# A change to a kernel

A Trainium2 kernel in raw Bass. Each change is traced through the code before it is run; then its result is given, and at the end why.

## The inputs

The reference program's inputs, by name, type and shape:

~~~text
L0_attn_x: float32 [2, 1024, 128]
L0_attn_Wq: float32 [512, 128]
L0_attn_Wk: float32 [512, 128]
L0_attn_Wv: float32 [1024, 128]
L0_attn_Wa: float32 [1024, 128]
L0_attn_ba: float32 [1024]
L0_attn_Wb: float32 [8, 128]
L0_attn_bb: float32 [8]
L0_attn_Wg: float32 [1024, 128]
L0_attn_Wo: float32 [128, 1024]
L0_attn_qc_w: float32 [512, 1, 4]
L0_attn_qc_b: float32 [512]
L0_attn_kc_w: float32 [512, 1, 4]
L0_attn_kc_b: float32 [512]
L0_attn_vc_w: float32 [1024, 1, 4]
L0_attn_vc_b: float32 [1024]
L0_attn_ln_w: float32 [128]
L0_attn_ln_b: float32 [128]
L0_ffn_router_w: float32 [8, 128]
L0_ffn_w1: float32 [128, 1536]
L0_ffn_w2: float32 [1536, 128]
L1_attn_w_kv_down: float32 [128, 128]
L1_attn_w_kv_up: float32 [128, 2048]
L1_attn_w_q: float32 [128, 1024]
L1_attn_w_out: float32 [1024, 128]
L1_ffn_W_router: float32 [128, 8]
L1_ffn_b_router: float32 [8]
L1_ffn_W1: float32 [8, 128, 512]
L1_ffn_b1: float32 [8, 512]
L1_ffn_W2: float32 [8, 512, 128]
L1_ffn_b2: float32 [8, 128]
~~~

## The kernel

This version passes the check below. Parts that the changes do not touch are left out, as marked.

~~~python
from contextlib import ExitStack
import concourse.bass as bass
from concourse import mybir
F32 = mybir.dt.float32
BF16 = mybir.dt.bfloat16
I32, U32 = mybir.dt.int32, mybir.dt.uint32
ALU = mybir.AluOpType
ACT = mybir.ActivationFunctionType
AX = mybir.AxisListType
P = 128
B, T, C = 2, 1024, 128
NT = B * T // P
H, DK, DV, TAPS = 8, 64, 128, 4
G = H * DK // P
TS = 64
NS = T // TS
CH = 16
NC = TS // CH
BK = 4
NB = CH // BK
# ... lines 21 to 34 stand in the diff
    def __init__(self, engine, semaphore):
        self.engine, self.semaphore, self.count = engine, semaphore, 0
    def step(self, instruction):
        self.count += 1
        instruction.then_inc(self.semaphore, 1)
        self.engine.wait_ge(self.semaphore, self.count)
def stage_end(nc, sems):
    numbers = sorted(s.num for s in sems)
    first = [n for n in numbers if n - 1 not in numbers]
    last = [n for n in numbers if n + 1 not in numbers]
    for lo, hi in zip(first, last):
        nc.gpsimd.sem_clear(range(lo, hi + 1))
    nc.all_engine_barrier()
def make_constants(nc, pool, made, cst):
    ch = Chain(pool, made)
    select = nc.gpsimd.affine_select
    for name, value in (("ident", 1.0), ("centre", 1.0 / P - 1.0)):
        fill = 0.0 if name == "ident" else 1.0 / P
        ch.step(nc.gpsimd.memset(cst[name][:, :], value))
        ch.step(select(out=cst[name][:, :], in_=cst[name][:, :], pattern=[[-1, P]], compare_op=ALU.is_equal,
                       fill=fill, base=0, channel_multiplier=1))
    ch.step(nc.gpsimd.memset(cst["eps"][:, :], EPS))
    ch.step(nc.gpsimd.memset(cst["minus_half"][:, :], -0.5))
    ch.step(nc.gpsimd.memset(cst["mean_rows"][:, :], 1.0 / P))
# ... lines 59 to 61 left out
def make_masks(nc, ch, cst):
    select = nc.gpsimd.affine_select
    ch.step(nc.gpsimd.memset(cst["head_masks"][:, :, :], -1.0 / DK))
    for part in range(2):
        for i in range(NB):
            rows = slice(BK * H * i, BK * H * (i + 1))
            v = cst["head_masks"][rows, part, :].rearrange("p (i h s) -> p i h s", i=NB, h=H)
# ... lines 69 to 82 left out
        ch.step(select(out=v, in_=v, pattern=[[-2 * BK, G]], compare_op=ALU.is_ge, fill=0.0, base=0,
                       channel_multiplier=1))
        ch.step(select(out=v, in_=v, pattern=[[2 * BK, G]], compare_op=ALU.is_ge, fill=0.0, base=2 * BK - 1,
                       channel_multiplier=-1))
    ch.step(nc.gpsimd.memset(cst["above_diag"][:, :], 0.0))
    ch.step(select(out=cst["above_diag"][:, :], in_=cst["above_diag"][:, :], pattern=[[-1, P]],
                   compare_op=ALU.is_ge, fill=-1e30, base=0, channel_multiplier=1))
    ch.step(nc.gpsimd.memset(cst["lower"][:, :, :], 1.0))
    ch.step(select(out=cst["lower"][:, :, :], in_=cst["lower"][:, :, :], pattern=[[1, NE], [-1, NE]],
                   compare_op=ALU.is_gt, fill=0.0, base=0, channel_multiplier=0))
    ch.step(nc.gpsimd.memset(cst["ident16"][:, :], 1.0))
    ch.step(select(out=cst["ident16"][:, :], in_=cst["ident16"][:, :], pattern=[[-1, P]],
                   compare_op=ALU.is_equal, fill=0.0, base=0, channel_multiplier=1))
def delta_attention(nc, cst, ps, d, res):
    with ExitStack() as ctx:
        def sb(name, shape, dt=F32):
            return ctx.enter_context(nc.sbuf_tensor(name, shape, dt))
        def sem(name):
            return ctx.enter_context(nc.semaphore(name))
# ... lines 102 to 104 left out
        N = B * TS
        HALF = 4 * N
        PAD = LOOK + 1
        xT = sb("xT", [P, B, PAD + T])
        taps = sb("taps", [P, TAPS, 2 * G * P + H * DV])
        wa = sb("wa", [P, H * DV])
        wg = sb("wg", [P, H * DV])
        wb = sb("wb", [P, H])
        wo = sb("wo", [P, H, C])
# ... lines 114 to 116 left out
        ln_w = sb("ln_w", [P, 1])
        ln_b = sb("ln_b", [P, 1])
# ... lines 119 to 121 left out
        load_x, load_w, load_b, cst_made = sem("a_load_x"), sem("a_load_w"), sem("a_load_b"), sem("a_cst_made")
        load_wo, load_late = sem("a_load_wo"), sem("a_load_late")
        load_tap = [sem(f"a_load_tap{j}") for j in range(TAPS)]
        with ExitStack() as once:
            wraw = once.enter_context(nc.sbuf_tensor("wraw", [P, 2 * G * P + H * DV], F32))
            wtap = once.enter_context(nc.sbuf_tensor("wtap", [P, TAPS, 2 * G * P + H * DV], F32))
            with nc.Block() as block:
                @block.sync
                def _(sp):
                    for lo, hi, name in ((0, G * P, "WqT"), (G * P, 2 * G * P, "WkT"), (2 * G * P, 2 * G * P + H * DV, "WvT")):
                        sp.dma_start(wraw[:, lo:hi], d[name]).then_inc(load_x, 16)
                    for j in range(TAPS):
                        sp.dma_start(wtap[:, j, :], d["taps"][j, :].partition_broadcast(P)).then_inc(load_tap[j], 16)
# ... lines 135 to 137 left out
                    for b in range(B):
                        sp.dma_start(xT[:, b, PAD:PAD + T], d["xT"][:, b, :]).then_inc(load_w, 16)
# ... lines 140 to 142 left out
                    sp.dma_start(wo[:, :, :], d["WoT"]).then_inc(load_wo, 16)
# ... lines 144 to 183 left out
        gate = sb("gate", [P, H * N])
        cs = sb("cs", [P, H * N])
        sq = sb("sq", [P, H * N])
        NEAR = B * NBLK * 6
        PART = H * N // 4
        var_rows = sb("var_rows", [P, PART])
        rstd = sb("rstd", [P, H])
        rate_rows = sb("rate_rows", [H, N])
        rates_dram = nc.dram_tensor("rates_dram", (2, H, N), F32).ap()
        var_dram = nc.dram_tensor("var_dram", (2, 4, PART), F32).ap()
        rstd_dram = nc.dram_tensor("rstd_dram", (2, P, H), F32).ap()
        near_rows = sb("near_rows", [P, NEAR])
        near_dram = nc.dram_tensor("near_dram", (2, P, NEAR), F32).ap()
        names = ("ring_done ring_act ring_dve rates_stored near_stored var_stored var_in rstd_stored rates_in0 rates_in1 near_in0 near_in1 rstd_in near_done copied m_done scaled normed rstd_done gated "
                 "prepared d_done r_made diag_made kt_made k_kept ends_stored masks_made masks_chain")
        S = {n: sem("a_" + n) for n in names.split()}
        two = lambda n: [sem(f"a_{n}{b}") for b in range(B)]
# ... lines 201 to 203 left out
        decay_in = [[sem(f"a_decay_in{b}{k}") for k in range(DS)] for b in range(B)]
        dve_chain, pool_chain = sem("a_dve_chain"), sem("a_pool_chain")
        every = list(S.values()) + [dve_chain, pool_chain] + decay_in[0] + decay_in[1]
        for pair in (z_ready, w_ready, wt_ready, wt_kept, p_ready, s_ready, s_back, o_ready, o_kept):
            every += pair
        PRODUCTS = tuple(f"p{j}" for j in range(2 * NC))
        BY_DVE = ("wo",) + PRODUCTS
        BOTH = [["k0.0"], ["k0.1"], ["k1.0"], ["k1.1", "p0"],
                ["q0.0"], ["q0.1"], ["b", "a0"], ["n", "a1", "p1"],
                ["wo.0"], ["wo.1"], ["a2"], ["a3", "p2"],
                ["g0.0"], ["g0.1"], ["c0"], ["p3"],
                ["g1.0"], ["g1.1"], ["c1"], ["p4"],
                ["var", "q1.0"], ["q1.1"], ["v0.0"], ["v0.1", "p5"],
# ... lines 217 to 225 stand in the diff
        def bank(ring, f, item):
            return ps[:, BANKS[(ring.done(f, item) - 1) % len(BANKS)], :]
        def product_of(f, j):
            return NC * f + (j + 1) // 2, 1 - j % 2
        def pe_item(pe, ring, f, nx, name, at_next, at_last):
            item, _, half = name.partition(".")
            r = ring.done(f, item)
            out = bank(ring, f, item)
            if r > len(BANKS) and half != "1":
                vector, count = ring.kept(r - len(BANKS))
                pe.wait_ge(S["ring_dve" if vector else "ring_act"], count)
            kind, j = item[0], item[-1]
            if item == "var":
                vector, count = ring.kept(ring.done(f, "c1"))
                pe.wait_ge(S["ring_act"], count)
                for u in range(4):
                    mm = pe.matmul(out[32 * u:32 * u + 32, 0:PART], lhsT=cst["mean_rows"][:, :],
                                   rhs=sq[:, u * PART:(u + 1) * PART], start=True, stop=True, skip_group_check=True)
            elif kind == "p":
# ... lines 245 to 248 left out
                pe.matmul(out[:, 0:2 * P], lhsT=keys[:, 0:P], rhs=keys, start=True, stop=True, skip_group_check=True)
                mm = pe.transpose(out[:, 2 * P:3 * P], keys[:, 0:P], cst["ident"][:, :])
            elif item == "wo":
                pe.wait_ge(S["gated"], 2 * f + 2)
                for h in {"0": range(H // 2), "1": range(H // 2, H)}[half]:
                    mm = pe.matmul(out[:, 0:C], lhsT=cs[:, h * N:(h + 1) * N], rhs=wo[:, h, :], start=(h == 0), stop=(h == H - 1))
# ... lines 255 to 257 left out
            elif kind == "g":
                x = xT[:, :, columns(at_last):columns(at_last) + TS]
# ... lines 260 to 263 left out
            elif kind == "c":
                of = o[:, nx, :, :, :].rearrange("p h b t -> p (h b t)")
                mm = pe.matmul(out, lhsT=cst["centre"][:, :], rhs=of[:, int(j) * HALF:(int(j) + 1) * HALF], start=True, stop=True)
            elif item == "n":
                pe.wait_ge(S["near_done"], 3 * (f + 1))
                for g in range(G):
                    mm = pe.matmul(out[32 * g:32 * g + 32, 0:NEAR], lhsT=cst["head_sum"][:, :],
                                   rhs=near[:, g, :, :, :].rearrange("p b n e -> p (b n e)"), start=True, stop=True,
                                   skip_group_check=True)
# ... lines 273 to 275 left out
            else:
                for u in range(2) if half == "" else [int(half)]:
                    part = out[:, u * N:(u + 1) * N].rearrange("p (b t) -> p b t", b=B)
# ... lines 279 to 285 left out
                    else:
                        mm = pe.matmul(part, lhsT=wa[:, t * P:(t + 1) * P], rhs=xT[:, :, columns(at_next):columns(at_next) + TS], start=True, stop=True,
                                       skip_group_check=True)
            if half != "0":
                mm.then_inc(S["ring_done"], 1)
        def act_item(act, ring, f, nx, name):
# ... lines 292 to 296 left out
            if item in PRODUCTS:
# ... lines 298 to 301 left out
                nc.scalar.copy(kt[:, n % 2, :], out[:, 2 * P:3 * P]).then_inc(S["kt_made"], 1)
# ... lines 303 to 305 left out
            if item == "var":
                if f >= 1:
                    act.wait_ge(S["var_stored"], 16 * f)
# ... lines 309 to 317 left out
            elif item == "dt":
                if f >= 1:
                    act.wait_ge(S["ends_stored"], 16 * f)
                last_one = nc.scalar.copy(ends[:, :], out[0:HB * NC, 0:P])
            elif kind == "g":
                if j == "0":
                    act.wait_ge(S["gated"], 2 * f + 2)
                part = gate[:, int(j) * HALF:(int(j) + 1) * HALF]
                last_one = run(part, out, ACT.Tanh, scale=0.5)
            elif kind == "c":
                part = slice(int(j) * HALF, (int(j) + 1) * HALF)
                nc.scalar.copy(cs[:, part], out)
                last_one = run(sq[:, part], out, ACT.Square)
            else:
                if item == "k0" and f >= 1:
# ... lines 333 to 335 left out
                for u in range(2):
                    part = out[:, u * N:(u + 1) * N].rearrange("p (b t) -> p b t", b=B)
                    t = 2 * int(j) + u
                    if kind == "q":
                        last_one = run(qk[:, t, :, :], part, ACT.Silu, bias=conv_b[:, t:t + 1])
                    elif kind == "k":
                        last_one = run(qk[:, G + t, :, :], part, ACT.Silu, bias=conv_b[:, G + t:G + t + 1])
                    elif kind == "v":
                        last_one = run(vd[:, nx, t, :, :], part, ACT.Silu, bias=conv_b[:, 2 * G + t:2 * G + t + 1])
                    else:
                        run(th[:, t, :, :], part, ACT.Tanh, bias=bias_a[:, 1, t:t + 1], scale=0.5)
                        last_one = run(ex[:, t, :, :], part, ACT.Exp, bias=bias_a[:, 2, t:t + 1], scale=-1.0)
            last_one.then_inc(S["ring_act"], 1)
        flat = lambda x: x[:, :, :, :].rearrange("p h b t -> p (h b t)")
        def wait_kept(engine, ring, f, item):
# ... lines 351 to 357 stand in the diff
                    dve.wait_ge(S["rstd_in"], 16 * f)
                nc.vector.tensor_tensor(cs[:, part], cs[:, part], sq[:, part], ALU.mult).then_inc(S["scaled"], 1)
            if q in (5, 6) and post:
                part = slice((q - 5) * HALF, (q - 4) * HALF)
                dve.wait_ge(S["normed"], f + 1)
                if f:
                    wait_kept(dve, ring, f - 1, f"g{q - 5}")
                stt(out=cs[:, part], in0=gate[:, part], scalar=1.0, in1=cs[:, part], op0=ALU.add, op1=ALU.mult).then_inc(
                    S["gated"], 1)
            if q == 11 and post:
                dve.wait_ge(S["ring_done"], ring.done(f, "wo"))
                tile = res[:, at_last + 1:at_last + 2, :]
                nc.vector.tensor_tensor(tile, tile, bank(ring, f, "wo")[:, 0:C].unsqueeze(1), ALU.add).then_inc(S["ring_dve"], 1)
            if not pre:
                return
            decay_steps = {8: (0, 0), 9: (1, 0), 10: (2, 0), 12: (3, 0), 16: (0, 1), 17: (1, 1), 18: (2, 1), 19: (3, 1)}
            if q in decay_steps:
                decays_piece(dve, ch, ring, f, nx, *decay_steps[q])
            inverse_steps = {13: [(1, 0)], 14: [(0, 0), (2, 0)], 15: [(3, 0)], 20: [(4, 0)], 21: [(5, 0)],
                             22: [(6, 0), (0, 1)], 23: [(1, 1)], 24: [(2, 1)], 25: [(3, 1)], 26: [(4, 1), (5, 1)], 27: [(6, 1)],
                             28: [(7, 2)], 29: [(8, 2)], 30: [(9, 2), (10, 2)], 31: [(11, 2)]}
            for step, half in inverse_steps.get(q, []):
                inverse_piece(dve, ch, ring, f, nx, step, half)
        tt, ts, stt = nc.vector.tensor_tensor, nc.vector.tensor_scalar, nc.vector.scalar_tensor_tensor
        def decays_piece(dve, ch, ring, f, nx, step, half):
            part = slice(half * HALF, (half + 1) * HALF)
            D, inv = (di[:, m, :, :].rearrange("p n t -> p (n t)")[:, part] for m in (2 * nx, 1))
            t = flat(th)[:, part]
            if step == 0:
# ... lines 387 to 389 left out
                ch.step(ts(inv, flat(ex)[:, part], 1.0, None, ALU.add))
# ... lines 391 to 395 left out
            if step == 3:
                dve.wait_ge(S[f"rates_in{half}"], 16 * (f + 1))
                r = flat(rr)[:, part]
                stt(out=r, in0=r, scalar=1.0, in1=inv, op0=ALU.add, op1=ALU.mult).then_inc(S["r_made"], 1)
        def inverse_piece(dve, ch, ring, f, nx, step, half):
# ... lines 401 to 405 left out
            if step in (0, 1):
                dve.wait_ge(S[f"near_in{half}"], 16 * (f + 1))
# ... lines 408 to 439 left out
        def act_norm(act, ring, f):
            act.wait_ge(S["scaled"], 2 * f + 2)
            nc.scalar.activation(cs[:, :], cs[:, :], ACT.Identity, bias=ln_b[:, 0:1], scale=ln_w[:, 0:1]).then_inc(S["normed"], 1)
# ... lines 443 to 449 left out
        def pool_prepare(pool, ring, f, nx, part, after=None):
# ... lines 451 to 480 left out
        def pool_rstd(pool, ch, ring, f):
            pool.wait_ge(S["var_in"], 16 * (f + 1))
            ch.step(nc.gpsimd.tensor_scalar(rstd[:, :], rstd[:, :], EPS / DK, None, ALU.add))
            nc.gpsimd.tensor_tensor(rstd[:, :], rstd[:, :], cst["minus_half"][:, :], ALU.pow).then_inc(S["rstd_done"], 1)
        def dd_of(f):
            return di[:, 2 * f, :, :].rearrange("p (h b c) (i s) -> p h b c i s", h=H, b=B, s=BK)
        def pool_keys(pool, cc, b):
# ... lines 488 to 490 left out
            nc.gpsimd.tensor_tensor(kfull[:, n % 4, :, :], kt[:, n % 2, :].unsqueeze(1).to_broadcast([P, G, P]),
                                    cst["pair_rows"][:, :].unsqueeze(2).to_broadcast([P, G, P]), ALU.mult).then_inc(
# ... lines 493 to 496 left out
        def sp_store_ends(sp, ring, f, of):
            wait_kept(sp, ring, f, "dt")
            sp.dma_start(ends_dram[of % 2], ends[:, :]).then_inc(S["ends_stored"], 16)
        def sp_spread_rates(sp, ring, f, nx):
# ... lines 501 to 508 left out
            for half in range(2):
                heads = slice(half * H // 2, (half + 1) * H // 2)
                sp.dma_start(rr[:, heads, :, :].rearrange("p h b t -> p (h b t)"),
                             rates_dram[nx, heads, :].rearrange("h n -> (h n)").partition_broadcast(P)).then_inc(S[f"rates_in{half}"], 16)
# ... lines 513 to 515 left out
                sp.dma_start(gn[:, heads, :, :, :].rearrange("p (g r) b n e -> p g (r b n e)", r=2),
                             rows.rearrange("g r e -> g (r e)").partition_broadcast(P)).then_inc(S[f"near_in{half}"], 16)
        def sp_spread_rstd(sp, ring, f):
            wait_kept(sp, ring, f, "var")
            sp.dma_start(var_dram[f % 2], var_rows[0:P:32, :]).then_inc(S["var_stored"], 16)
            sp.wait_ge(S["var_stored"], 16 * (f + 1))
            sp.dma_start(rstd[:, :], var_dram[f % 2].rearrange("j (x y) -> (j x) y", y=H)).then_inc(S["var_in"], 16)
            sp.wait_ge(S["rstd_done"], f + 1)
            sp.dma_start(rstd_dram[f % 2], rstd[:, :]).then_inc(S["rstd_stored"], 16)
            sp.wait_ge(S["rstd_stored"], 16 * (f + 1))
            sp.dma_start(sq[:, :], rstd_dram[f % 2].rearrange("p y -> (p y)").partition_broadcast(P)).then_inc(S["rstd_in"], 16)
        def sp_load_decay(sp, cc):
            f, c = cc // NC % 2, cc % NC
            rows = ends_dram[f].rearrange("(g h b c) v -> h b c g v", g=G, h=2, b=B)
            for b in range(B):
                if cc >= DS:
                    sp.wait_ge(s_ready[b], cc - DS + 1)
                for h in range(2):
                    sp.dma_start(decay[DK * h:DK * h + DK, cc % DS, b, :, :], rows[h, b, c].partition_broadcast(DK)).then_inc(
                        decay_in[b][cc % DS], 16)
        first_products = ps[:, 2, :]
        with nc.Block() as block:
# ... lines 538 to 555 left out
            def _(act):
# ... lines 557 to 561 left out
                nc.scalar.copy(kt[:, 0, :], first_products[:, 2 * P:3 * P]).then_inc(wt_kept[0], 1)
# ... lines 563 to 596 left out
        with nc.Block() as block:
            @block.tensor
            def _(pe):
                halves_of_v = (slice(0, DV // 2), slice(DV // 2, DV))
                def start(cc, b):
# ... lines 602 to 607 left out
                    pe.matmul(z_of(b), lhsT=cst["ident"][:, :], rhs=vdc[:, c], start=True, stop=False,
                              skip_group_check=True)
# ... lines 610 to 612 left out
                    for g in range(G):
                        for half in halves_of_v:
                            mm = pe.matmul(zo[half, :, g, :], lhsT=state[:, b, g, half],
                                           rhs=kq[:, f % 2, b, c, :, :, g, :, :].rearrange("p q i h s -> p (q i) (h s)"),
                                           start=False, stop=(g == G - 1), skip_group_check=True)
# ... lines 618 to 626 left out
                def take_off(cc, b, i):
                    n = B * cc + b
                    pe.wait_ge(wt_kept[b], NB * cc + i + 1)
                    if i == 0 and n >= 1:
                        first = cc - 1 + b
                        wait_kept(pe, both, first // NC, f"p{2 * (first % NC) + 1 - b}")
                    cols = slice(BK * H * (i + 1), BK * H * (i + 2))
                    pe.matmul(ps[:, b, cols], lhsT=wt[:, b, :], rhs=gq[:, n % 4, 0, cols], start=False, stop=True,
                              skip_group_check=True).then_inc(z_ready[b], 1)
                def finish(cc, b):
                    n = B * cc + b
                    pe.wait_ge(wt_kept[b], NB * (cc + 1))
                    pe.matmul(ps[:, b, P:2 * P], lhsT=wt[:, b, :], rhs=gq[:, n % 4, 1, :], start=False, stop=True,
                              skip_group_check=True).then_inc(o_ready[b], 1)
                    if n >= 1:
                        pe.wait_ge(S["k_kept"], n)
                    if cc >= 1:
                        pe.wait_ge(s_back[b], cc)
                    for g in range(G):
                        mm = pe.matmul(ps[:, 4 + b, g * P:(g + 1) * P], lhsT=kfull[:, n % 4, g, :], rhs=wt[:, b, :],
                                       start=False, stop=True, skip_group_check=True)
# ... lines 648 to 654 stand in the diff
                    if cy >= 0:
                        turn(cy, y, 2)
                    ring(0)
                    if cy >= 0:
                        take_off(cy, y, 2)
                    turn(cc, x, 0)
                    ring(1)
                    take_off(cc, x, 0)
                    if cy >= 0:
                        turn(cy, y, 3)
# ... lines 665 to 669 left out
                    ring(3)
                turn(last_chunk, 1, 2)
                take_off(last_chunk, 1, 2)
                turn(last_chunk, 1, 3)
                finish(last_chunk, 1)
            @block.sync
            def _(sp):
                for cc in range(NC * NS):
                    f, c = cc // NC, cc % NC
                    if f and c == 0:
# ... lines 680 to 694 stand in the diff
                for cc, x, f, j in halves:
                    nx = 1 - f % 2
                    if j or f:
                        of, oj = (f, j - 1) if j else (f - 1, 2 * NC - 1)
# ... lines 699 to 713 stand in the diff
            def _(act):
                def keep(cc, b, i):
                    act.wait_ge(wt_ready[b], NB * cc + i + 1)
                    if i == 0 and cc >= 1:
                        act.wait_ge(p_ready[b], cc)
                    rows = slice(BK * H * i, BK * H * (i + 1))
                    nc.scalar.copy(wt[rows, b, :], ps[rows, 2, 0:P]).then_inc(wt_kept[b], 1)
                def put_back(cc, b):
                    act.wait_ge(s_ready[b], cc + 1)
# ... lines 723 to 729 stand in the diff
                        keep(cy, y, 2)
                    ring(0)
                    keep(cc, x, 0)
                    ring(1)
                    if cy >= 0:
                        keep(cy, y, 3)
                    keep(cc, x, 1)
                    ring(2)
                    ring(3)
                    if cc >= 1:
# ... lines 740 to 746 stand in the diff
            @block.vector
            def _(dve):
                ch = Chain(dve, dve_chain)
                def solve(cc, b, i):
                    f, c = cc // NC, cc % NC
                    dve.wait_ge(z_ready[b], NB * cc + i + 1)
                    if f and c == 0 and i == 0:
                        dve.wait_ge(S["m_done"], f)
                        dve.wait_ge(S["diag_made"], 2 * f)
                    zi = z_of(b)[:, i].unsqueeze(2).to_broadcast([P, H, BK, BK])
# ... lines 757 to 773 left out
                for cc, x, f, j in halves:
                    def piece(k):
                        dve_piece(dve, ch, both, f, 1 - f % 2, 4 * j + k, max(f - 2, -1))
# ... lines 777 to 779 left out
                    if j or f:
                        of, oj = (f, j - 1) if j else (f - 1, 2 * NC - 1)
                        pc, pb = product_of(of, oj)
                        dve.wait_ge(S["kt_made"], B * pc + pb)
                        dve_masks(B * pc + pb, bank(both, of, f"p{oj}"), S["ring_dve"])
# ... lines 785 to 788 left out
                    piece(1)
                    solve(cc, x, 1)
                    piece(2)
                    if cy >= 0:
                        outputs(cy, y)
                    piece(3)
                    if cy >= 0:
                        update(cy, y)
                solve(last_chunk, 1, 2)
                solve(last_chunk, 1, 3)
# ... lines 799 to 830 stand in the diff
    groups = range(NT // GT)
    with ExitStack() as own:
        def sb(n, shape, dt=F32):
            return own.enter_context(nc.sbuf_tensor(f"{name}_{n}", shape, dt))
        total, mean, var, std = (sb(n, [P, NT]) for n in ("total", "mean", "var", "std"))
        sq = sb("sq", [P, NT, C])
        centred, squared, summed, rooted, done, turned, stored, chain = (
            ctx.enter_context(nc.semaphore(f"{name}_{n}")) for n in
            ("centred", "squared", "summed", "rooted", "done", "turned", "stored", "chain"))
        wide = [P, GT, C]
        def of(x, g):
            return x[:, GT * g:GT * g + GT]
        with nc.Block() as block:
            @block.sync
            def _(sp):
# ... lines 846 to 850 left out
                if out is not None:
                    for g in groups:
                        sp.wait_ge(done, g + 1)
                        sp.dma_start(of(out, g), of(res, g)).then_inc(stored, 16)
                    sp.wait_ge(stored, 16 * len(groups))
            @block.vector
            def _(dve):
                ch = Chain(dve, chain)
                for g in groups:
                    ch.step(nc.vector.tensor_reduce(of(total, g), of(res, g), axis=AX.X, op=ALU.add))
                    ch.step(nc.vector.tensor_scalar(of(mean, g), of(total, g), 1.0 / C, None, ALU.mult))
                    nc.vector.tensor_tensor(of(res, g), of(res, g), of(mean, g).unsqueeze(2).to_broadcast(wide),
                                            ALU.subtract).then_inc(centred, 1)
                for g in groups:
                    dve.wait_ge(squared, g + 1)
                    nc.vector.tensor_reduce(of(var, g), of(sq, g), axis=AX.X, op=ALU.add).then_inc(summed, 1)
# ... lines 867 to 872 left out
            def _(act):
                for g in groups:
                    act.wait_ge(centred, g + 1)
                    nc.scalar.activation(of(sq, g), of(res, g), ACT.Square).then_inc(squared, 1)
                for g in groups:
                    act.wait_ge(summed, g + 1)
                    nc.scalar.activation(of(std, g), of(var, g), ACT.Sqrt, bias=cst["eps"][:, 0:1], scale=1.0 / C).then_inc(
# ... lines 880 to 894 left out
def route(nc, ctx, cst, ps, xT, wr, bias, comb, name):
    with ExitStack() as own:
        def sb(n, shape):
            return own.enter_context(nc.sbuf_tensor(f"{name}_{n}", shape, F32))
        score, shifted, part = sb("score", [P, NT, NE]), sb("shifted", [P, NT, NE]), sb("part", [P, NT, NE])
        above, equal = sb("above", [P, NT, NE, NE]), sb("equal", [P, NT, NE, NE])
        rank, total = sb("rank", [P, NT, NE]), sb("total", [P, NT])
        logits, scored, shift_done, exp_done, chain = (ctx.enter_context(nc.semaphore(f"{name}_{n}")) for n in
# ... lines 903 to 905 left out
        with nc.Block() as block:
            @block.tensor
            def _(pe):
                for n in range(NT):
                    mm = pe.matmul(out[:, n, :], lhsT=xT[:, n * P:(n + 1) * P], rhs=wr[:, :], start=True, stop=True,
                                   skip_group_check=True)
                mm.then_inc(logits, 1)
            @block.scalar
            def _(act):
# ... lines 915 to 917 left out
                else:
                    act.wait_ge(shift_done, 1)
                    nc.scalar.activation(part[:, :, :], shifted[:, :, :], ACT.Exp).then_inc(exp_done, 1)
# ... lines 921 to 951 left out
def experts(nc, ctx, cst, ps, xT, res, comb, w1, w2, widths, b1, b2, name):
# ... lines 953 to 957 left out
    with ExitStack() as own:
# ... lines 959 to 965 left out
        sems = {n: ctx.enter_context(nc.semaphore(f"{name}_{n}")) for n in
                "up rect_a rect_v relu_done kept_v down added start turned turned_kept bias_done chain".split()}
        total = first[NE]
        squared = b1 is None
        with nc.Fori(0, NT // QT // PASSES) as it:
            def part(s):
# ... lines 972 to 977 left out
            with nc.Block() as block:
                @block.tensor
                def _(pe):
# ... lines 981 to 989 left out
                    def down(E):
                        e = E % NE
                        if squared:
                            pe.wait_ge(sems["rect_v"], hidden_until(E))
                        else:
                            pe.wait_ge(sems["rect_a"], (hidden_until(E) + 1) // 2)
                            pe.wait_ge(sems["rect_v"], hidden_until(E) // 2)
                        if E >= 2:
                            pe.wait_ge(sems["added"], QT * (E - 1))
                        for t in range(QT):
                            for j in range(tiles[e]):
                                mm = pe.matmul(ps[:, 4 + e % 2, t * P:(t + 1) * P], lhsT=hT[:, e % 2, j, t * P:(t + 1) * P],
                                               rhs=w2[:, first[e] + j, :], start=(j == 0), stop=(j == tiles[e] - 1),
                                               skip_group_check=True)
                        mm.then_inc(sems["down"], 1)
                    def bias(s):
# ... lines 1006 to 1010 left out
                        for t in range(QT):
                            mm = pe.matmul(ps[:, 7, t * P:(t + 1) * P], lhsT=nowT[:, t, :], rhs=b2[:, :], start=True, stop=True,
                                           skip_group_check=True)
# ... lines 1014 to 1026 left out
                def _(act):
                    for E in range(PASSES * NE):
                        e = E % NE
                        if e == 0 and not squared:
                            act.wait_ge(sems["turned"], E // NE + 1)
                            nc.scalar.copy(nowT[:, :, :], ps[0:NE, 6, :].rearrange("p (t e) -> p t e", t=QT)).then_inc(
                                sems["turned_kept"], 1)
                        for m, M in hidden(E):
# ... lines 1035 to 1039 left out
                            elif m % 2 == 0:
                                act.wait_ge(sems["up"], M + 1)
                                if E >= 2:
                                    act.wait_ge(sems["down"], E - 1)
                                nc.scalar.activation(place(e, m), ps[:, m % 4, :], ACT.Relu, bias=b1[:, m:m + 1]).then_inc(
                                    sems["rect_a"], 1)
                @block.vector
                def _(dve):
                    ch = Chain(dve, sems["chain"])
                    def rectify(E):
                        e = E % NE
                        for m, M in hidden(E):
                            if not squared and m % 2 == 0:
                                continue
                            if E >= 2:
                                dve.wait_ge(sems["down"], E - 1)
# ... lines 1056 to 1076 left out
                    for E in range(PASSES * NE):
# ... lines 1078 to 1080 left out
                        dve.wait_ge(sems["down"], E + 1)
                        if E >= 1:
                            dve.wait_ge(sems["added"], QT * E)
# ... lines 1084 to 1087 left out
                        if e == NE - 1:
                            dve.wait_ge(sems["added"], QT * (E + 1))
# ... lines 1090 to 1092 left out
            stage_end(nc, list(sems.values()))
# ... lines 1094 to 1096 left out
def softmax_attention(nc, ctx, cst, ps, weights, xT, yT, blank):
    HD = AH * AD
    wdown, wq, wkv = weights
    with ExitStack() as own:
        def sb(n, shape, dt=F32):
            return own.enter_context(nc.sbuf_tensor("b_" + n, shape, dt))
        def sem(n):
            return ctx.enter_context(nc.semaphore("b_" + n))
# ... lines 1105 to 1114 left out
        fill_made, filled = sem("fill_made"), sem("filled")
        lat_done, lat_kept, piece_done, piece_kept_a, piece_kept_v = (sem(n) for n in (
            "lat_done", "lat_kept", "piece_done", "piece_kept_a", "piece_kept_v"))
        s_done, max_done, exp_done, recip_done, spread_done, t_done, t_kept_a, t_kept_v, o_done, recip_kept, y_done = (
            sem(n) for n in ("s_done", "max_done", "exp_done", "recip_done", "spread_done", "t_done", "t_kept_a",
                             "t_kept_v", "o_done", "recip_kept", "y_done"))
        every = [fill_made, filled, lat_done, lat_kept, piece_done, piece_kept_a, piece_kept_v, s_done, max_done, exp_done, recip_done,
# ... lines 1122 to 1141 left out
        def kept_chunk(w, c):
            count = sum(x == by_scalar[c] for x in by_scalar)
# ... lines 1144 to 1159 left out
        with nc.Block() as block:
            @block.tensor
            def _(pe):
                def project(hp, bank, piece):
# ... lines 1164 to 1170 left out
                    else:
                        for t in range(4):
                            n = 4 * m + t
                            mm = pe.matmul(bank[:, t * P:(t + 1) * P], lhsT=latT[:, n * P:(n + 1) * P],
                                           rhs=wkv[:, HD + hp * P:HD + (hp + 1) * P], start=True, stop=True,
                                           skip_group_check=True)
                    mm.then_inc(piece_done, 1)
                def wait_kept_chunk(w, c):
                    by_act, count = kept_chunk(w, c)
                    pe.wait_ge(t_kept_a if by_act else t_kept_v, count)
# ... lines 1181 to 1190 left out
                def scores(w):
# ... lines 1192 to 1196 left out
                    for long in (False, True):
# ... lines 1198 to 1201 left out
                        for c0, c1 in pieces:
                            diagonal = c0 // 512 == (n - 1) // 512
                            for h in range(2):
# ... lines 1205 to 1209 left out
                                mm = pe.matmul(scores_of(w, long, h)[:, c0:c1],
                                               lhsT=qT[rows, f, b * T + i * P:b * T + (i + 1) * P],
                                               rhs=kT[rows, f, b * T + c0:b * T + c1], start=not diagonal, stop=True,
                                               skip_group_check=True)
# ... lines 1214 to 1223 left out
                def values(w):
                    hp, b, k = units[w]
                    f = hp % 2
                    for c in range(CHUNKS):
                        if c >= CHUNKS - 2:
                            wait_kept_chunk(w, c)
                    if w % PW == 0:
                        a, d = kept_until(hp, len(ROUND))
                        pe.wait_ge(piece_kept_v, d)
                    if w:
                        pe.wait_ge(y_done, w)
                    for long in (False, True):
                        n = tiles(w, long)
                        for j in range(n):
                            for h in range(2):
                                cols = slice(AD * h, AD * h + AD)
                                pe.matmul(ps[cols, 7, long * P:(long + 1) * P], lhsT=v[:, f, b * TT + j, cols],
                                          rhs=probT[:, at_probT(w, long, h * n + j), :], start=(j == 0), stop=(j == n - 1),
                                          skip_group_check=True)
# ... lines 1243 to 1283 left out
            def _(act):
                def keep_piece(hp, bank, piece):
# ... lines 1286 to 1289 left out
                    else:
                        nc.scalar.copy(kT[:, hp % 2, cols], bank).then_inc(piece_kept_a, 1)
                def exponent(w, j):
                    long, h = j // 2, j % 2
                    act.wait_ge(max_done, 4 * w + j + 1)
                    nc.scalar.activation(prob[long][:, h, 0:tiles(w, long) * P], scores_of(w, long, h), ACT.Exp,
                                         bias=nmax[:, w % 2, j:j + 1],
                                         accum_out=total[:, w % 2, j:j + 1]).then_inc(exp_done, 1)
                def keep_recips(w):
                    act.wait_ge(o_done, w + 1)
                    nc.scalar.copy(recipT[:, :], ps[:, 7, 2 * P:4 * P]).then_inc(recip_kept, 1)
                for m in range(4):
                    act.wait_ge(lat_done, m + 1)
                    nc.scalar.copy(latT[:, m * 512:(m + 1) * 512], ps[:, m, :]).then_inc(lat_kept, 1)
# ... lines 1304 to 1323 left out
            def _(sp):
                slots = blank[2].rearrange("(k p) e -> p k e", p=P)
                sp.wait_ge(fill_made, 2)
                sp.dma_start(slots[:, :, 0:C], blank[1][:, :].unsqueeze(1).to_broadcast(
                    [P, slots.shape[1], C])).then_inc(filled, 16)
                sp.dma_start(slots[:, :, C:ROW], blank[0][:, :].bitcast(F32).unsqueeze(2),
                             allow_slow_non_contiguous=True).then_inc(filled, 16)
# ... lines 1331 to 1379 left out
BLOCKS = TOP * NT // HALVES + NE - 1
# ... lines 1381 to 1384 left out
def sparse_experts(nc, ctx, cst, ps, wout, yT, res, xT, weights, loads, blank, out):
# ... lines 1386 to 1390 left out
    with ExitStack() as own:
# ... lines 1392 to 1397 left out
        S = {n: ctx.enter_context(nc.semaphore("s_" + n)) for n in names}
# ... lines 1399 to 1402 left out
        before, ones = sb("before", [P, P]), sb("ones", [P, P])
        count_i, count = sb("count_i", [P, BLOCKS], I32), sb("count", [P, BLOCKS])
        small_i, region, order = sb("small_i", [P, 2, NE], I32), sb("region", [P, NE]), sb("order", [P, NE])
        place = sb("place", [P, GT, TOP, NT // GT, 1], I32)
        total, mean, var, std = (sb(n, [P, NT]) for n in ("total", "mean", "var", "std"))
        sq = sb("sq", [P, NT, C])
# ... lines 1409 to 1430 left out
        def of(x, s):
# ... lines 1432 to 1440 left out
        with nc.Block() as block:
# ... lines 1442 to 1606 left out
            def _(act):
# ... lines 1608 to 1624 left out
                def rectify(k):
# ... lines 1626 to 1628 left out
                    for j in range(J - 1):
                        run = nc.scalar.activation(hT[:, k % 2, j, :], hidden(k, j), ACT.Relu,
                                                   bias=w2s[:, k % 3, F1 + j:F1 + j + 1])
# ... lines 1632 to 1635 left out
                def out_root(s):
                    act.wait_ge(S["out_summed"], s + 1)
                    nc.scalar.activation(of(std, s), of(var, s), ACT.Sqrt, bias=cst["eps"][:, 0:1],
                                         scale=1.0 / C).then_inc(S["out_rooted"], 1)
# ... lines 1640 to 1656 left out
            def _(dve):
# ... lines 1658 to 1662 left out
                def centre(s, done):
# ... lines 1664 to 1669 left out
                def scale(s, rooted, done):
                    dve.wait_ge(S[rooted], s + 1)
                    ch.step(nc.vector.reciprocal(of(std, s), of(std, s)))
                    tt(of(res, s), of(res, s), of(std, s).unsqueeze(2).to_broadcast(wide), ALU.mult).then_inc(S[done], 1)
# ... lines 1674 to 1834 left out
def program(nc, d, out):
    with ExitStack() as ctx:
        def sb(name, shape, dt=F32):
            return ctx.enter_context(nc.sbuf_tensor(name, shape, dt))
        ps = ctx.enter_context(nc.psum_tensor("ps", [P, 8, 512], F32))
        cst = {"ident": sb("ident", [P, P]), "centre": sb("centre", [P, P]), "mean_col": sb("mean_col", [P, 1]), "minus_half": sb("minus_half", [P, H]), "mean_rows": sb("mean_rows", [P, 32]),
               "head_sum": sb("head_sum", [P, 32]), "head_masks": sb("head_masks", [P, 2, P]), "eps": sb("eps", [P, 1]),
               "pair_rows": sb("pair_rows", [P, G]), "lower": sb("lower", [P, NE, NE]),
               "above_diag": sb("above_diag", [P, P], BF16),
               "ident16": sb("ident16", [P, P], BF16)}
        stream = sb("stream", [P, 1 + NT, C])
        res = stream[:, 1:, :]
        delta_attention(nc, cst, ps, d, stream)
        xT = sb("xTn", [C, B * T])
# ... lines 1849 to 1880 left out
def lay_out(i):
# ... lines 1882 to 1884 left out
    pre = "L0_attn_"
    chan = lambda v, n: v.reshape(n, P).T
    taps = np.concatenate([a[pre + n + "_w"][:, 0, :] for n in ("qc", "kc", "vc")], 0).T
# ... lines 1888 to 1912 left out
~~~

## The check

Each version is built for the chip and then run in the instruction-level simulator with its race detector on. The run must end, and the outputs must be finite and agree with the reference within bounds. A version can fail by a data race, a semaphore race, a deadlock, NaN or inf, wrong values, a read of memory that it has not written, or a refusal by the build. The simulator fills memory that was never written with NaN and refuses most reads of bytes that still belong to an earlier tile.

## Change 1, to the kernel above

~~~diff
--- before.py
+++ after.py
@@ -21,14 +21,25 @@
 EPS = 1e-5
 LOOK = TAPS - 1
 class Ring:
-    def __init__(self, slots, by_vector):
-        self.slots, self.by_vector = slots, by_vector
+    def __init__(self, slots, by_vector, ending=None):
+        self.slots, self.by_vector, self.ending = slots, by_vector, ending or slots
         self.names = [name for part in slots for name in part]
-        self.order = list(dict.fromkeys(name.split(".")[0] for name in self.names))
+        self.order = self.items(slots)
+        self.last_order = self.items(self.ending)
+    @staticmethod
+    def items(slots):
+        return list(dict.fromkeys(name.split(".")[0] for part in slots for name in part))
+    def slots_of(self, f):
+        return self.ending if f == NS - 1 else self.slots
+    def order_of(self, f):
+        return self.last_order if f == NS - 1 else self.order
     def done(self, f, item):
-        return f * len(self.order) + self.order.index(item) + 1
+        return f * len(self.order) + self.order_of(f).index(item) + 1
     def kept(self, count):
-        filled = [self.order[k % len(self.order)] for k in range(count)]
+        f, n = divmod(count, len(self.order))
+        if f >= NS:
+            f, n = NS - 1, count - (NS - 1) * len(self.order)
+        filled = self.order * f + self.order_of(f)[:n]
         vector = filled[-1] in self.by_vector
         return vector, sum((item in self.by_vector) == vector for item in filled)
 class Chain:
@@ -217,9 +228,8 @@
                 ["v1.0"], ["v1.1"], ["v2.0"], ["v2.1", "p6"],
                 ["v3.0"], ["v3.1"], ["dt"], ["p7"]]
         POST = ("wo", "g0", "g1", "c0", "c1", "var")
-        both = Ring(BOTH, BY_DVE)
+        both = Ring(BOTH, BY_DVE, [[x for x in part if x.split(".")[0] in POST + PRODUCTS] for part in BOTH])
         only_pre = Ring([[x for x in part if x.split(".")[0] not in POST + PRODUCTS] for part in BOTH], BY_DVE)
-        only_post = Ring([["wo.0", "wo.1"], ["g0.0", "g0.1", "g1.0", "g1.1", "c0", "c1", "var"]], BY_DVE)
         BANKS = (3, 6, 7)
         def columns(n):
             return PAD + min(max(n, 0), NS - 1) * TS
@@ -351,7 +361,7 @@
             vector, count = ring.kept(ring.done(f, item))
             engine.wait_ge(S["ring_dve" if vector else "ring_act"], count)
         def dve_piece(dve, ch, ring, f, nx, q, at_last):
-            post, pre = "wo" in ring.order, "k0" in ring.order
+            post, pre = "wo" in ring.order_of(f), "k0" in ring.order_of(f)
             if q in (0, 1) and post:
                 part = slice(q * HALF, (q + 1) * HALF)
                 if f:
@@ -648,7 +658,7 @@
                     mm.then_inc(p_ready[b], 1)
                 for cc, x, f, j in halves:
                     def ring(k):
-                        for item in both.slots[4 * j + k]:
+                        for item in both.slots_of(f)[4 * j + k]:
                             pe_item(pe, both, f, 1 - f % 2, item, f + 1, f - 1)
                     y, cy = 1 - x, cc - 1 + x
                     start(cc, x)
@@ -680,15 +690,15 @@
                         sp_store_ends(sp, both, f - 1, f)
                         sp.wait_ge(S["ends_stored"], 16 * f)
                     sp_load_decay(sp, cc)
-                    if c == 1:
+                    if c == 1 and f < NS - 1:
                         sp_spread_rates(sp, both, f, 1 - f % 2)
                     if c == NC - 1:
                         sp_spread_rstd(sp, both, f)
                 sp.wait_ge(S["rstd_in"], 16 * NS)
                 for half in range(2):
-                    sp.wait_ge(S[f"rates_in{half}"], 16 * NS)
+                    sp.wait_ge(S[f"rates_in{half}"], 16 * (NS - 1))
                 for half in range(2):
-                    sp.wait_ge(S[f"near_in{half}"], 16 * NS)
+                    sp.wait_ge(S[f"near_in{half}"], 16 * (NS - 1))
             @block.gpsimd
             def _(pool):
                 ch = Chain(pool, pool_chain)
@@ -699,15 +709,16 @@
                         pc, pb = product_of(of, oj)
                         pool.wait_ge(S["kt_made"], B * pc + pb)
                         pool_keys(pool, pc, pb)
-                    if j == 1:
+                    if j == 1 and f < NS - 1:
                         pool_prepare(pool, both, f, nx, "near")
-                    if j == 5:
+                    if j == 5 and f < NS - 1:
                         scan(ch, nc.gpsimd.tensor_tensor, f, nx)
                     if j == 6:
                         pool_rstd(pool, ch, both, f)
+                    if j == 6 and f < NS - 1:
                         pool_prepare(pool, both, f, nx, 0, (S["k_kept"], B * pc + pb))
                         pool_prepare(pool, both, f, nx, 1)
-                    if j == 7:
+                    if j == 7 and f < NS - 1:
                         pool_values(pool, both, f, nx, 0)
                         pool_values(pool, both, f, nx, 1)
             @block.scalar
@@ -723,7 +734,7 @@
                     nc.scalar.copy(ps[:, 4 + b, :].rearrange("p (g v) -> p g v", g=G), state[:, b, :, :]).then_inc(s_back[b], 1)
                 for cc, x, f, j in halves:
                     def ring(k):
-                        for item in both.slots[4 * j + k]:
+                        for item in both.slots_of(f)[4 * j + k]:
                             act_item(act, both, f, 1 - f % 2, item)
                     y, cy = 1 - x, cc - 1 + x
                     if cy >= 0:
@@ -740,7 +751,7 @@
                         put_back(cc - 1, x)
                     if j == 0:
                         act_norm(act, both, f)
-                    if j in (3, 4):
+                    if j in (3, 4) and f < NS - 1:
                         act_diagonal(act, f, 1 - f % 2, j - 3)
                 keep(last_chunk, 1, 2)
                 keep(last_chunk, 1, 3)
@@ -799,32 +810,93 @@
                 outputs(last_chunk, 1)
                 update(last_chunk, 1)
         stage_end(nc, every)
+        cs_last, sq_last, gate_last = (taps[:, k, 0:H * N] for k in range(3))
+        ends_of = ("centred", "squared", "var_done", "var_kept", "gate_done", "gate_kept", "out_done", "scaled", "normed", "gated")
+        E = {n: sem("a_end_" + n) for n in ends_of}
         with nc.Block() as block:
             @block.tensor
             def _(pe):
-                for item in only_post.names:
-                    pe_item(pe, only_post, 0, 1, item, 0, NS - 1)
-                for item in only_post.slots[0]:
-                    pe_item(pe, only_post, 1, 1, item, 0, NS - 1)
+                def out(k, values):
+                    pe.wait_ge(E["gated"], 2 * k + 2)
+                    for h in range(H):
+                        mm = pe.matmul(ps[:, 6 + k, 0:C], lhsT=values[:, h * N:(h + 1) * N], rhs=wo[:, h, :], start=(h == 0),
+                                       stop=(h == H - 1))
+                    mm.then_inc(E["out_done"], 1)
+                of = o[:, 1, :, :, :].rearrange("p h b t -> p (h b t)")
+                for k in range(2):
+                    pe.matmul(ps[:, k, :], lhsT=cst["centre"][:, :], rhs=of[:, k * HALF:(k + 1) * HALF], start=True,
+                              stop=True).then_inc(E["centred"], 1)
+                x = xT[:, :, columns(NS - 1):columns(NS - 1) + TS]
+                for h in range(H):
+                    mm = pe.matmul(ps[:, 2 + h // 4, h % 4 * N:(h % 4 + 1) * N].rearrange("p (b t) -> p b t", b=B),
+                                   lhsT=wg[:, h * P:(h + 1) * P], rhs=x, start=True, stop=True, skip_group_check=True)
+                    if h % 4 == 3:
+                        mm.then_inc(E["gate_done"], 1)
+                pe.wait_ge(E["squared"], 2)
+                for u in range(4):
+                    mm = pe.matmul(ps[32 * u:32 * u + 32, 4, 0:PART], lhsT=cst["mean_rows"][:, :],
+                                   rhs=sq_last[:, u * PART:(u + 1) * PART], start=True, stop=True, skip_group_check=True)
+                mm.then_inc(E["var_done"], 1)
+                out(0, cs)
+                out(1, cs_last)
             @block.scalar
             def _(act):
-                act_norm(act, only_post, 0)
-                for item in only_post.order:
-                    act_item(act, only_post, 0, 1, item)
-                act_norm(act, only_post, 1)
+                def norm(k, values):
+                    act.wait_ge(E["scaled"], 2 * k + 2)
+                    nc.scalar.activation(values, values, ACT.Identity, bias=ln_b[:, 0:1], scale=ln_w[:, 0:1]).then_inc(
+                        E["normed"], 1)
+                for k in range(2):
+                    part = slice(k * HALF, (k + 1) * HALF)
+                    act.wait_ge(E["centred"], k + 1)
+                    nc.scalar.activation(sq_last[:, part], ps[:, k, :], ACT.Square).then_inc(E["squared"], 1)
+                    nc.scalar.copy(cs_last[:, part], ps[:, k, :])
+                act.wait_ge(E["var_done"], 1)
+                nc.scalar.copy(var_rows[:, :], ps[:, 4, 0:PART]).then_inc(E["var_kept"], 1)
+                norm(0, cs[:, :])
+                for k in range(2):
+                    act.wait_ge(E["gate_done"], k + 1)
+                    nc.scalar.activation(gate_last[:, k * HALF:(k + 1) * HALF], ps[:, 2 + k, :], ACT.Tanh, scale=0.5).then_inc(
+                        E["gate_kept"], 1)
+                norm(1, cs_last)
             @block.gpsimd
             def _(pool):
                 ch = Chain(pool, pool_chain)
-                pool_rstd(pool, ch, only_post, 0)
+                pool_rstd(pool, ch, both, 0)
             @block.sync
             def _(sp):
-                sp_spread_rstd(sp, only_post, 0)
+                sp.wait_ge(E["var_kept"], 1)
+                sp.dma_start(var_dram[0], var_rows[0:P:32, :]).then_inc(S["var_stored"], 16)
+                sp.wait_ge(S["var_stored"], 16)
+                sp.dma_start(rstd[:, :], var_dram[0].rearrange("j (x y) -> (j x) y", y=H)).then_inc(S["var_in"], 16)
+                sp.wait_ge(S["rstd_done"], 1)
+                sp.dma_start(rstd_dram[0], rstd[:, :]).then_inc(S["rstd_stored"], 16)
+                sp.wait_ge(S["rstd_stored"], 16)
+                sp.dma_start(sq_last, rstd_dram[0].rearrange("p y -> (p y)").partition_broadcast(P)).then_inc(S["rstd_in"], 16)
             @block.vector
             def _(dve):
-                ch = Chain(dve, dve_chain)
-                for f in range(2):
-                    for q in range(32):
-                        dve_piece(dve, ch, only_post, f, 1, q, NS - 2 + f)
+                def scale(values, factors):
+                    for k in range(2):
+                        part = slice(k * HALF, (k + 1) * HALF)
+                        nc.vector.tensor_tensor(values[:, part], values[:, part], factors[:, part], ALU.mult).then_inc(
+                            E["scaled"], 1)
+                def gating(n, values, gates):
+                    dve.wait_ge(E["normed"], n + 1)
+                    for k in range(2):
+                        part = slice(k * HALF, (k + 1) * HALF)
+                        stt(out=values[:, part], in0=gates[:, part], scalar=1.0, in1=values[:, part], op0=ALU.add,
+                            op1=ALU.mult).then_inc(E["gated"], 1)
+                def add(n):
+                    dve.wait_ge(E["out_done"], n + 1)
+                    tile = res[:, NS - 1 + n:NS + n, :]
+                    nc.vector.tensor_tensor(tile, tile, ps[:, 6 + n, 0:C].unsqueeze(1), ALU.add)
+                scale(cs, sq)
+                gating(0, cs, gate)
+                add(0)
+                dve.wait_ge(S["rstd_in"], 16)
+                scale(cs_last, sq_last)
+                dve.wait_ge(E["gate_kept"], 2)
+                gating(1, cs_last, gate_last)
+                add(1)
         stage_end(nc, every)
 def layer_norm(nc, ctx, cst, ps, res, xT, name, loads=(), arrived=(), out=None):
     GT = 4
~~~

### Trace

1. The diff, hunk by hunk.
 - `Ring` gains `ending`, used when `f == NS - 1`. `done` and `kept` follow it.
 - `both` gets an ending with only POST and PRODUCTS names. `only_post` goes.
 - `dve_piece` takes `post` and `pre` from `order_of(f)`.
 - The PE and ACT `ring(k)` loops use `slots_of(f)`.
 - SP skips `sp_spread_rates` at f = 15, and its final waits on `rates_in*` and `near_in*` become `16 * (NS - 1)`.
 - Pool skips `pool_prepare`, `scan` and `pool_values` at f = 15. ACT skips `act_diagonal` there.
 - The epilogue is rewritten: ten new semaphores `E`, `cs_last`, `sq_last` and `gate_last` inside `taps`, PSUM banks 0-4, 6 and 7, and `res` tiles 15 and 16.

2. Ring arithmetic. The full order is k0 k1 p0 q0 b a0 n a1 p1 wo a2 a3 p2 g0 c0 p3 g1 c1 p4 var q1 v0 p5 v1 v2 p6 v3 dt p7, which is 29 items. The ending order is p0 p1 wo p2 g0 c0 p3 g1 c1 p4 var p5 p6 p7, which is 14.
 - At f = 0, `done(0,"k0")` is 1. At f = 14, p7 is 14·29+29 = 435. At f = 15, p0 is 436 and p7 is 449.
 - `kept(435)` gives divmod (15, 0), so `filled` is 15 full orders ending in p7, by vector. `kept(449)` gives (15, 14), the ending order whole.
 - Does the ring skip a bank? Item 435 uses index 434 % 3 = 2 and 436 uses 435 % 3 = 0. The rotation continues, and `kept(r - 3)` for r = 436 is `kept(433)`, in f = 14. The count closes.

3. `only_pre` passes no ending, so `ending or slots` keeps its old behaviour. `slots_of` keeps 32 parts in the ending, some of them empty, so index `4 * j + k` up to 31 is valid.

4. DVE at f = 15: `pre` is False and `post` True, so scaling, gating and the `wo` addition run and the function returns before decays and inverse. `r_made` and `m_done` get no sixteenth round. Printed consumers: `dve.wait_ge(S["m_done"], f)` at f = 15 needs 15, from rounds 0 to 14; `S["diag_made"], 2 * f` needs 30, and ACT makes two per f over 15 rounds. Both are met.

5. SP at f = 15, c = 0: `sp_store_ends(sp, both, 14, 15)` waits for `dt` of f = 14, which still exists. `sp_spread_rstd` at c = 3 waits for `var` of f = 15, still in the ending, and `pool_rstd` runs at j = 6 without a guard. `rates_in*` and `near_in*` receive 15 rounds of 16, equal to `16 * (NS - 1)` = 240. These close.

6. Products at f = 15. `product_of(f, j)` is `NC * f + (j + 1) // 2, 1 - j % 2`.
 - p0 is (60, 1), p1 is (61, 0), p6 is (63, 1), p7 is (64, 0). Chunks end at 63, so p7 belongs to the stage after the last.
 - The ending keeps p7 because `PRODUCTS` covers `p0` to `p7`, so PE still issues it in part 31.
 - At every f, p7 works on chunk 4(f+1), stage f+1. Its matmuls read `keys`, 256 columns per batch and chunk. That is the width of `kq[:, f % 2, b, c, ...]`, as used by `start`. Stage f+1's prepared operands come from Pool at j = 6 of stage f, by `pool_prepare(pool, both, f, nx, 0, ...)` and part 1.

7. What orders p7 behind that preparation? Between j = 6 and part 31 the printed PE waits are the ring, z, w and k ones, none of them about Pool's preparation. A correct p7 needs a wait on it, and `S["prepared"]` has no printed wait in `pe_item`. The wait would sit in lines 245 to 248, which are left out and which the diff does not alter.
 - After the previous `stage_end` the semaphores start from zero: the old final wait was 16·NS for 16 rounds, and `n` waits for `3 * (f + 1)`. A p7 wait on the same scale would ask for the sixteenth round.
 - The diff now delivers only rounds 0 to 14. In the old version round 15 was prepared too, so no guard at f = 15 was needed.
 - The text of the wait is not visible. The dependency itself is shown by the printed indices, and the removed producer by the guard `if j == 6 and f < NS - 1`.

8. If p7 blocks, what follows? PE is in order, so the statements after the loop, `turn(last_chunk, 1, 2)` and `finish(last_chunk, 1)`, never issue. DVE's `solve(last_chunk, 1, 2)` waits on `z_ready` and ACT's `keep` on `wt_ready`. All stop before the epilogue.

9. Were p7 unblocked, its data would be old but initialised, and its result is unused: DVE masks for p7 run only in the next stage's j = 0. That case is harmless.

10. Epilogue operands. `taps` is [128, 4, 2048] fp32, so `[:, k, 0:1024]` fits. Its readers ended with the previous block, and ACT writes `sq_last`, `cs_last` and `gate_last` before their readers.
 - `sq_last`: Square, then `squared` 2, then PE, then `var_done`, `var_kept`, and the DMA that overwrites it. `scale(cs_last, sq_last)` waits for `rstd_in` 16, behind that chain.
 - `cs_last` copies precede the ACT copy that signals `var_kept`; the Trainium skill's PSUM page calls the ScalarE queue strict FIFO.
 - `normed` 1 and 2, `gated` 2 and 4, `out_done` 1 and 2 all agree.

11. Epilogue PSUM. Banks 0 and 1 hold centred values, 2 and 3 gates, 4 the variance, 6 and 7 outputs. ACT reads bank k only after `centred` or `gate_done`, and PE does not return to it. DVE reads bank 6 for the first of the two tiles, and PE writes bank 7 for the second. The Trainium skill's PSUM page reports different banks as clean. `res[:, NS - 1 + n:NS + n, :]` gives tiles 15 and 16, the old `at_last + 1` for 14 and 15.

12. `E` is not added to `every`, so the closing `stage_end(nc, every)` leaves its counts (`gated` 4, for example) standing when the local `ctx` ends. If a later stage gets those numbers, its waits could pass early. How numbers are reused after release is not printed, and the Trainium skill does not say. This is a second, later risk.

13. Weighing. The ring count, SP counts and epilogue close. The earliest fault is p7 at f = 15: it is still issued for chunk 64, while the preparation it depends on has been removed. An unchanged wait for that sixteenth round is never met, on any schedule. The uncleared `E` semaphores come after it. The forecast is a hang in the last stage of the main block, qualified by the left-out lines 245 to 248.

Verdict before the run: it deadlocks (chance of passing: 27 in 100).

### Result

The version deadlocked.

~~~text
DeadlockException: Deadlock detected!
simulate(): machine quiescent with 14 timeline(s) still parked — deadlock:
  The program has branches, so an instruction said to be still to come may never run.
  Core 0: PE is stuck at I-7770 (Matmult, kernel.py:259): a_copied (Sem124) is 240 and must be >= 256. Everything found on this core that adds to it has run; PL I-9888 (TensorCopy, kernel.py:481) is the last in program order.
  Core 0: PL is stuck at I-17199 (EventSemaphore, just before kernel.py:57): barrier_Pool_Activation_PE_DVE_SP_gather (Sem96) is 1 and must be >= 4. SP I-17208 (Drain, just before kernel.py:868) would add 1, but comes 1 instruction after I-17197, where SP is stuck; 46 more instructions would add to it.
  Core 0: ACT is stuck at I-12840 (EventSemaphore, just before kernel.py:312): a_ring_done (Sem110) is 448 and must be >= 449. PE I-7771 (Matmult, kernel.py:260) would add 1, but comes 1 instruction after I-7770, where PE is stuck.
  Core 0: DVE is s
~~~

## Trying a fix

Step 7 found it. PE waits at p7's first product matmul (line 259) for `a_copied` 256. Pool's fifteen rounds leave 240, and ACT needs p7's `ring_done` 449. Chunk 64 does not exist, so the ending must omit p7, which nothing consumes. Step 12's uncleared `E` is mended too.

~~~diff
--- before.py
+++ after.py
@@ -229,5 +229,5 @@
                 ["v3.0"], ["v3.1"], ["dt"], ["p7"]]
         POST = ("wo", "g0", "g1", "c0", "c1", "var")
-        both = Ring(BOTH, BY_DVE, [[x for x in part if x.split(".")[0] in POST + PRODUCTS] for part in BOTH])
+        both = Ring(BOTH, BY_DVE, [[x for x in part if x.split(".")[0] in POST + PRODUCTS[:-1]] for part in BOTH])
         only_pre = Ring([[x for x in part if x.split(".")[0] not in POST + PRODUCTS] for part in BOTH], BY_DVE)
         BANKS = (3, 6, 7)
@@ -898,5 +898,5 @@
                 gating(1, cs_last, gate_last)
                 add(1)
-        stage_end(nc, every)
+        stage_end(nc, every + list(E.values()))
 def layer_norm(nc, ctx, cst, ps, res, xT, name, loads=(), arrived=(), out=None):
     GT = 4
~~~

The last ring item becomes p6, number 448, which already ran. `take_off` asks for no product later than p6, and Pool and DVE use p6 last, so PE and ACT pass together. The empty part 31 keeps the indices. The ten `E` counts are now cleared before their numbers can serve again. The main risk is the epilogue and later stages, which the deadlock hid; their printed counts close. Chance of passing: 85 in 100.

The patched version passed the check.

The run confirms that dropping p7 from the ending cures the deadlock; the patched version was not run on a chip. It adds no wait and gives up no part of the change. The `stage_end(nc, every + list(E.values()))` hunk was never run without the other, so its need is not proven. The first try's "which nothing consumes" is too wide: in the failing version `act_item` would still copy p7 to `kt`, and ACT is parked on the `ring_done` that this copy needs. It is that copy that no printed line would read, as Pool's keys and DVE's masks for p7 belong to a next stage that never comes.

## Why change 1 failed

The deciding rule, from the message and the code, is that a wait for a count needs as many increments as it asks for; with every increment already run, no schedule ends it. In the kernel before the change Pool prepared at f = 15 too, so the look-ahead product had its round although its result was not used. A chip would hang as well, since nothing that adds to `a_copied` is left to run there either.

The trace in hindsight. The forecast was right. Step 6 decided it by working out that p7 "belongs to the stage after the last" and is still issued, and step 7 joined that to the removed producer. Step 8 names the wrong stop for ACT: `ring(3)` comes before `keep(last_chunk, 1, 2)`, and the message parks ACT on `ring_done`, not on `wt_ready`. Its stop for DVE does not fit the loop either: of the `take_off` calls for the last chunk only the one with i = 2 comes after the loop, and that one serves `solve(last_chunk, 1, 3)`, so `solve(last_chunk, 1, 2)` should pass its `z_ready` wait. The message is cut off before it names DVE's stop, and the call with i = 1 is in left-out lines. Step 7's list of printed PE waits is loose: none is on z, and it omits `s_back`, but its point that none is on the preparation holds.

Step 7 rested on left-out lines: it guessed a wait of unknown text, which the message then named. Step 4 also leaned on unprinted increments of `m_done` and `diag_made`. Which Pool helper adds to `a_copied` stays unprinted.

The first run settles the hang and step 2's count of 449 for p7. The pass of the patched version bears out the ring count up to 448 and the epilogue's counts in step 10 and its use of banks in step 11.

Step 12's uncleared `E` was not tested alone: the hang came first, and the patched version clears the ten semaphores, so no run shows what they would have done.

To carry over. When a change stops a producer in a loop's last round, list every consumer still issued in that round, including look-ahead items that serve the next round, and compare each wait's target with the increments that remain.
